# A change to a kernel

A Trainium2 kernel in raw Bass. Each change is traced through the code before it is run; then its result is given, and at the end why.

## The inputs

The reference program's inputs, by name, type and shape:

~~~text
x: float32 [3125, 256]
src: int32 [50000]
dst: int32 [50000]
edge_type_16: int32 [50000]
edge_weight1: float32 [50000, 1]
L0_gnn_w1: float32 [16, 128, 2, 2]
L0_gnn_loop_w1: float32 [256, 256]
L0_gnn_b1: float32 [256]
L0_gnn_w2: float32 [16, 128, 2, 2]
L0_gnn_loop_w2: float32 [256, 256]
L0_gnn_b2: float32 [256]
L0_ffn_Wr: float32 [256, 8]
L0_ffn_br: float32 [8]
L0_ffn_W1: float32 [8, 256, 256]
L0_ffn_b1: float32 [8, 256]
L0_ffn_g1: float32 [8, 256]
L0_ffn_be1: float32 [8, 256]
L0_ffn_m1: float32 [8, 256]
L0_ffn_v1: float32 [8, 256]
L0_ffn_W2: float32 [8, 256, 256]
L0_ffn_b2: float32 [8, 256]
L0_ffn_g2: float32 [8, 256]
L0_ffn_be2: float32 [8, 256]
L0_ffn_m2: float32 [8, 256]
L0_ffn_v2: float32 [8, 256]
L0_ffn_Wo: float32 [8, 256, 256]
L0_ffn_bo: float32 [8, 256]
L1_gnn_W1: float32 [256, 256]
L1_gnn_b1: float32 [256]
L1_gnn_W2: float32 [256, 256]
L1_gnn_att_src: float32 [256]
L1_gnn_att_dst: float32 [256]
L1_gnn_b2: float32 [256]
L1_ffn_Wr: float32 [256, 8]
L1_ffn_br: float32 [8]
L1_ffn_W1: float32 [8, 256, 512]
L1_ffn_b1: float32 [8, 512]
L1_ffn_W2: float32 [8, 512, 256]
L1_ffn_b2: float32 [8, 256]
L1_ffn_gamma: float32 [256]
L1_ffn_beta: float32 [256]
L2_gnn_W_self: float32 [256, 256]
L2_gnn_W_neigh: float32 [256, 256]
L2_ffn_Wg: float32 [256, 8]
L2_ffn_bg: float32 [8]
L2_ffn_W1: float32 [8, 256, 1024]
L2_ffn_b1: float32 [8, 1024]
L2_ffn_W2: float32 [8, 1024, 256]
L2_ffn_b2: float32 [8, 256]
L3_gnn_W1: float32 [256, 256]
L3_gnn_a1_src: float32 [4, 64]
L3_gnn_a1_dst: float32 [4, 64]
L3_gnn_b1: float32 [256]
L3_gnn_ln_g: float32 [256]
L3_gnn_ln_b: float32 [256]
L3_gnn_W2: float32 [256, 256]
L3_gnn_a2_src: float32 [1, 256]
L3_gnn_a2_dst: float32 [1, 256]
L3_gnn_b2: float32 [256]
L3_ffn_attention_mask: float32 [8, 1, 1, 256]
L3_ffn_wr: float32 [256, 1]
L3_ffn_br: float32 [1]
L3_ffn_w1: float32 [256, 1024]
L3_ffn_b1: float32 [1024]
L3_ffn_w2: float32 [1024, 256]
L3_ffn_b2: float32 [256]
~~~

## The kernel

This version passes the check below. Parts that the changes do not touch are left out, as marked.

~~~python
from contextlib import ExitStack
import numpy as np
import concourse.bass as bass
from concourse import mybir
ALU = mybir.AluOpType
ACT = mybir.ActivationFunctionType
AX = mybir.AxisListType.X
F32 = mybir.dt.float32
BF16 = mybir.dt.bfloat16
I32 = mybir.dt.int32
U32 = mybir.dt.uint32
F16 = mybir.dt.float16
U16 = mybir.dt.uint16
P = 128
D = 256
DC = D // P
N = 3125
NPT = 125
NT = N // NPT
NPAD = NT * P
E = 50000
EC = 392
R = 16
# ... lines 24 to 28 left out
UN = 5
GW = UN * NPT
# ... lines 31 to 33 left out
BIG = float(2 ** 100)
MAXK = 32
TB = 256
NB_X = 32
# ... lines 38 to 42 left out
    def __init__(self, eng, sem):
        self.eng, self.sem, self.n = eng, sem, 0
# ... lines 45 to 53 left out
def hold(eng, sem, count):
    eng.wait_ge(sem, count)
    eng.sem_inc(Net.passed[eng.engine], 1)
def start(eng, *sems):
    for sem in sems:
# ... lines 59 to 62 left out
    def __init__(self, eng, sem, i, per):
        self.eng, self.sem, self.i, self.per, self.n = eng, sem, i, per, 0
# ... lines 65 to 76 left out
    def __init__(self, nc, tag):
        self.nc, self.tag, self.ctx, self.sems = nc, tag, ExitStack(), []
# ... lines 79 to 84 left out
            def _(sp):
                for sem in self.sems:
                    sp.sem_clear(sem)
    def sb(self, name, shape, dt=F32):
        return self.ctx.enter_context(self.nc.sbuf_tensor(f"{self.tag}_{name}", shape, dt))
    def sem(self, name):
        self.sems.append(self.ctx.enter_context(self.nc.semaphore(f"{self.tag}_{name}")))
        return self.sems[-1]
    def by_rows(self, name, n):
        return [Net.ctx.enter_context(self.nc.semaphore(f"{self.tag}_{name}{h}")) for h in range(n)]
# ... lines 95 to 105 left out
class EdgeInput:
    NAMES = ("dst", "src", "edge_type_16", "edge_weight1")
    def __init__(self, K, scope):
        nc = K.nc
        self.K = K
        self.s_filled = [Net.ctx.enter_context(nc.semaphore(f"filled{i}")) for i in range(4)]
        self.s_loaded = [Net.ctx.enter_context(nc.semaphore(f"edges_in{i}")) for i in range(4)]
        self.dst_i, self.src_i, self.et_i, self.w = self.tiles = [
            scope.enter_context(nc.sbuf_tensor(f"edges_{n}", [P, EC], F32 if n == "edge_weight1" else I32)) for n in self.NAMES]
# ... lines 115 to 133 left out
        block = ph.block()
        @block.gpsimd
        def _(pool):
            pool.iota(irow[:, :], [[1, P]], base=0, channel_multiplier=0).then_inc(iota_done, 1)
            pool.iota(icol[:, :], [[0, 1]], base=0, channel_multiplier=1).then_inc(iota_done, 1)
            pool.wait_ge(iota_done, 2)
            pool.memset(K.x[96:P, :, :], 0.0).then_inc(K.x_cleared, 1)
# ... lines 141 to 155 left out
        def _(sp):
            edges.load(sp, (0, 2))
        @block.scalar
        def _(act):
            edges.load(act, (1, 3))
# ... lines 161 to 164 left out
        step, sums, iota_done = ph.sem("step"), ph.sem("sums"), ph.sem("iota_done")
# ... lines 166 to 177 left out
        block = ph.block()
# ... lines 179 to 194 left out
        def _(pool):
            pool.iota(ecol_i[:, :], [[1, EC]], base=0, channel_multiplier=0).then_inc(iota_done, 1)
            pool.iota(bnum_i[:, :], [[1, NT]], base=0, channel_multiplier=0).then_inc(iota_done, 1)
        @block.scalar
        def _(act):
            for t in range(NT):
                act.wait_ge(s_pick, t + 1)
                act.copy(rowtot[:, t:t + 1], scan(t)[:, EC - 1:EC]).then_inc(s_total, 1)
        @block.tensor
        def _(pe):
            pe.wait_ge(s_total, NT)
            pe.matmul(ps_tot, K.ones[:, :], rowtot[:, :], start=True, stop=True).then_inc(sums, 1)
            pe.matmul(ps_before, K.before[:, :], rowtot[:, :], start=True, stop=True).then_inc(sums, 1)
# ... lines 208 to 285 left out
        step, loaded, taken = ph.sem("step"), ph.sem("loaded"), ph.sem("taken")
# ... lines 287 to 289 left out
        block = ph.block()
# ... lines 291 to 306 left out
        def _(sp):
            slots = K.rec_dram[0:KT * P, :].rearrange("(p k) c -> p k c", p=P)
            sp.dma_start(rec_sb[:, :, :], slots).then_inc(loaded, 16)
# ... lines 310 to 312 left out
class RelationInput:
    QR = 32
    def __init__(self, K, w_name, loop_name, pre_bias, post_bias, scope):
        nc = K.nc
        QR = self.QR
        self.K, self.names = K, (w_name, loop_name, pre_bias, post_bias)
        self.s_loaded, self.s_step = (Net.ctx.enter_context(nc.semaphore(n)) for n in ("relation_in", "relation_step"))
        def sb(name, shape, dt=F32):
            return scope.enter_context(nc.sbuf_tensor(f"relation_{name}", shape, dt))
# ... lines 322 to 328 left out
        with self.K.nc.allow_non_contiguous_dma(reason="small weights by block rows"):
# ... lines 330 to 335 left out
        K, QR = self.K, self.QR
# ... lines 337 to 351 left out
def relation_tables(K, tag, given, pre):
# ... lines 353 to 356 left out
    with Phase(nc, tag) as ph:
        step, s_late = ph.sem("step"), ph.sem("late")
        s_pre, s_tr, s_xt, s_mm, s_loop = ph.sem("pre"), ph.sem("tr"), ph.sem("xt"), ph.sem("mm"), ph.sem("loop")
# ... lines 360 to 363 left out
        SLOTS = 3
        held = K.x[:, 0:SLOTS * UN, :].rearrange("p (s u) d -> p s u d", u=UN)
        xin, xt = ph.sb("xin", [P, UN, D]), ph.sb("xt", [P, UN, DC, P])
        stage = ph.sb("stage", [P, UN, R, DC, P])
        block = ph.block()
# ... lines 369 to 395 left out
        def _(pool):
            pool.wait_ge(given.s_loaded, 80)
            for g in range(NT // UN):
                pool.wait_ge(s_x[g], 16)
                for u in range(UN):
                    here = held[0:NPT, g % SLOTS, u, :]
                    pool.tensor_tensor(here, here, given.late[0:NPT, :], ALU.add).then_inc(s_late, 1)
# ... lines 403 to 473 left out
def first_tables(K, tag, w_name, loop_name, scatter):
    nc = K.nc
    SLOTS, PARTS = 4, 7
# ... lines 477 to 482 left out
        s_tr, s_xt, s_mm, s_out = (ph.sem(n) for n in ("tr", "xt", "mm", "out"))
# ... lines 484 to 487 left out
        stage = ph.sb("stage", [P, SLOTS, R, D // 2, 2])
# ... lines 489 to 493 left out
        block = ph.block()
# ... lines 495 to 514 left out
        def _(pool):
            pool.iota(kt_i[:, :], [[1, KT]], base=0, channel_multiplier=0).then_inc(s_counted, 1)
            for j in range(EC):
                pool.indirect_dma_start(K.rec_dram, bass.IndirectOffsetOnAxis(addr[:, j:j + 1], 0),
                                        rec[:, j, :], None).then_inc(scattered[j % 2], 16)
# ... lines 520 to 603 left out
def edge_sum_cells(K, tag, table, rows, weights, first, many, head=None, tail=None, stored=None):
# ... lines 605 to 608 left out
    with Phase(nc, tag) as ph:
        s_zeroed, s_hot, s_mm, s_free = (ph.sem(n) for n in ("zeroed", "hot", "mm", "free"))
        s_one, s_out, moved = (ph.sem(n) for n in ("one", "out", "moved"))
        late = stored is not None
        stored = stored if late else ph.sem("stored")
# ... lines 614 to 622 left out
        stage = K.staged[:, 0:many * GW].rearrange("p (s t n) -> p s t n", t=UN, n=NPT)
        block = ph.block()
# ... lines 625 to 668 left out
        def _(act):
# ... lines 670 to 676 left out
            for t in range(NT):
# ... lines 678 to 692 left out
                act.copy(sums(side), zero[:, 0:D]).then_inc(s_free, 1)
        @block.sync
        def _(sp):
            if head is not None:
                head(sp)
            for g in range(NT // UN):
                sp.wait_ge(s_out, (g + 1) * UN * outs)
                sp.dma_start(K.cells[g, first:first + many].rearrange("s p n -> p s n"),
                             stage[:, :, :, :].rearrange("p s t n -> p s (t n)")).then_inc(stored, 16)
            if not late:
                sp.wait_ge(stored, NT // UN * 16)
        @block.tensor
        def _(pe):
            pe.sem_inc(s_mm, 1)
            pe.sem_inc(s_free, 2)
            pe.wait_ge(s_zeroed, 2 * outs)
            with pe.Fori(0, NG // RING) as i:
                for b in range(RING):
                    tiles = [nc.values_load(K.tile_of[0:1, bass.ds(i * (RING * G) + (b * G + u), 1)], engines=[pe.engine],
# ... lines 712 to 714 left out
                    for q, tile in enumerate(tiles):
                        side = tile % 2
                        hold(pe, s_free, tile + 1)
                        for u in range(q * PAIR, q * PAIR + PAIR):
                            for j in range(whole):
                                pe.matmul(K.ps[:, bass.ds(side * 4 + j, 1), 0:BW].rearrange("p a n -> p (a n)"), hot_src[:, b, u, :],
                                          hot_cell[:, b, u, j * BW:(j + 1) * BW], start=False, stop=True, skip_group_check=True)
                            if rest:
                                pe.matmul(K.ps[:, bass.ds(side * 4 + 3, 1), D:D + rest * NPT].rearrange("p a n -> p (a n)"),
                                          hot_src[:, b, u, :], hot_cell[:, b, u, whole * BW:many * NPT],
# ... lines 725 to 757 stand in the diff
            with act.Fori(0, NT // UN) as g:
                for s in range(NT):
                    c, b = g * NT + s, s % UN
                    hold(act, loaded[b], (g * UN + s // UN + 1) * 16)
                    hold(act, s_mm, c + 1)
                    act.copy(wide[:, b, :], cell[:, b, :]).then_inc(s_wide, 1)
# ... lines 764 to 799 stand in the diff
            pe.sem_inc(s_flip, 1)
# ... lines 801 to 819 stand in the diff
    heads, src_name, dst_name = scores if scores is not None else (0, None, None)
    wide = cols if gates is not None else D * len(w_names)
    full = wide + 2 * heads
    products = bool(w_names)
    LAG, XB, YB = 3, 2 * UN, UN
    with Phase(nc, tag) as ph:
        loaded, s_stats, s_aggr, s_var, s_rstd, s_inv = (ph.sem(n) for n in ("loaded", "stats", "aggr", "var", "rstd", "inv"))
        s_half, s_pre, s_tr, s_xt, s_mm = (ph.sem(n) for n in ("half", "pre", "tr", "xt", "mm"))
        s_post, s_apost, s_ppost, s_w, s_exp, s_sum = (ph.sem(n) for n in ("post", "apost", "ppost", "w", "exp", "sum"))
        step = ph.sem("step")
        if given_in is None:
            w_sb = ph.sb("w", [P, DC, max(full, 1)])
            vec = {n: ph.sb(f"vec_{n}", [P, c]) for n, c in vectors}
        else:
            w_sb, vec, loaded = given_in.w, given_in.vec, given_in.s_loaded
        s_formed = ph.sem("formed")
        stats, mv = ph.sb("stats", [P, NT, 6]), ph.sb("mv", [P, NT, 2])
        tools = Net()
        tools.vec, tools.mv, tools.s_exp, tools.s_sum, tools.s_half = vec, mv, s_exp, s_sum, s_half
# ... lines 839 to 848 left out
        block = ph.block()
# ... lines 850 to 974 left out
            def _(pool):
                keep(pool, s_formed)
        if has_pool:
            @block.gpsimd
            def _(pool):
                for t in range(NT):
                    pool.wait_ge(s_apost, t + 1)
                    pool_post(pool, t, tools).then_inc(s_ppost, 1)
# ... lines 983 to 1016 left out
        loaded, s_stats, s_aggr, s_var, s_rstd, s_inv = (ph.sem(n) for n in ("loaded", "stats", "aggr", "var", "rstd", "inv"))
        s_pre, s_tr, s_xt, s_y, s_kept, s_best = (ph.sem(n) for n in ("pre", "tr", "xt", "y", "kept", "best"))
        s_post, s_own, s_wide, s_mm, s_out, step = (ph.sem(n) for n in ("post", "own", "wide", "mm", "out", "step"))
# ... lines 1020 to 1024 left out
        cell, wide = ph.sb("cell", [P, CB, GW], U16), ph.sb("wide", [P, CB, GW])
        block = ph.block()
# ... lines 1027 to 1030 left out
        def _(sp):
            for n, name in enumerate((neigh_name, own_name)):
                sp.dma_start(w_sb[:, :, n * D:(n + 1) * D], K.inp[name].rearrange("(c p) n -> p c n", p=P)).then_inc(loaded, 16)
            for c in range(NB):
                if c >= CB:
                    sp.wait_ge(s_wide, c - CB + 1)
                sp.dma_start(cell[:, c % CB, :], K.cells[c // NT, c % NT, :, :]).then_inc(cell_in[c % CB], 16)
# ... lines 1038 to 1086 left out
        def _(pool):
            for t in range(NT):
                pool.wait_ge(s_kept, t + 1)
                pool.tensor_tensor(K.x[:, t, :], K.x[:, t, :], y[:, t % YB, D:2 * D], ALU.add).then_inc(s_own, 1)
# ... lines 1091 to 1100 left out
            def keep(t):
                act.wait_ge(s_y, t + 1)
                if t >= YB:
                    act.wait_ge(s_post, t - YB + 1)
                    act.wait_ge(s_own, t - YB + 1)
                act.copy(y[:, t % YB, :], ps_y(t)).then_inc(s_kept, 1)
# ... lines 1107 to 1171 left out
def normed(K):
    def pre(dve, i, tiles, row, tools):
        return [dve.tensor_scalar(row(t), K.x[:, t, :], tools.mv[:, t, 0:1], tools.mv[:, t, 1:2], ALU.subtract, ALU.mult)
                for t in tiles]
    return pre
class SoftmaxGates:
    exp = True
    def __init__(self, K, bias_name):
        self.K, self.bias_name = K, bias_name
# ... lines 1181 to 1186 left out
    def final(self, dve, link, ps, tools):
        logits, top = tools.logits[:, :, :], tools.top[:, :, 0]
        wide = [P, NT, 8]
# ... lines 1190 to 1194 left out
class TopTwoGates:
    exp = True
    def __init__(self, K, bias_name):
        self.K, self.bias_name = K, bias_name
# ... lines 1199 to 1208 left out
    def final(self, dve, link, ps, tools):
        logits, marked, top = tools.logits[:, :, :], tools.marked[:, :, :], tools.top[:, :, 0]
        wide = [P, NT, 8]
        dve.tensor_tensor(logits, logits, top.unsqueeze(2).to_broadcast(wide), ALU.subtract).then_inc(tools.s_sum, 1)
# ... lines 1213 to 1217 left out
class TokenWeights:
    exp = False
    def __init__(self, K, bias_name):
        self.K, self.bias_name = K, bias_name
# ... lines 1222 to 1226 left out
class ExpertInput:
    NE = 8
    ORDER = ["b1", "g1", "be1", "m1", "v1", "b2", "g2", "be2", "m2", "v2"]
    def __init__(self, K, scope):
        nc = K.nc
        self.K = K
        self.s_consts = Net.ctx.enter_context(nc.semaphore("expert_consts"))
        self.s_w = [Net.ctx.enter_context(nc.semaphore(f"expert_w{b}")) for b in range(2)]
        def sb(name, shape):
            return scope.enter_context(nc.sbuf_tensor(f"expert_{name}", shape, F32))
        self.w1, self.w2, self.wo = (sb(n, [P, 2, DC, D]) for n in ("w1", "w2", "wo"))
        self.bo, self.raw, self.raw2 = sb("bo", [P, self.NE, D]), sb("raw", [P, P]), sb("raw2", [32, P])
    def first(self, sp):
        ES = self.NE * DC
        for i, n in enumerate(self.ORDER):
            rows = self.K.inp[f"L0_ffn_{n}"].rearrange("e (c p) -> (e c) p", p=P)
            dst = self.raw[i * ES:(i + 1) * ES, :] if i < 8 else self.raw2[(i - 8) * ES:(i - 7) * ES, :]
            sp.dma_start(dst, rows).then_inc(self.s_consts, 16)
        sp.dma_start(self.bo[:, :, :].rearrange("p e d -> p (e d)"),
                     self.K.inp["L0_ffn_bo"].rearrange("e d -> (e d)").partition_broadcast(P)).then_inc(self.s_consts, 16)
# ... lines 1247 to 1253 stand in the diff
    HF = CH // 2
    with Phase(nc, tag) as ph:
        prep, turned = ph.sem("prep"), ph.sem("turned")
        consts, w_in = given.s_consts, given.s_w
        s_one, s_h1, s_two, s_h2, s_out, s_add = (ph.sem(n) for n in ("one", "h1", "two", "h2", "out", "add"))
        s_bias, s_root = ph.sem("bias"), ph.sem("root")
        w1, w2, wo, bo, raw, raw2 = given.w1, given.w2, given.wo, given.bo, given.raw, given.raw2
# ... lines 1261 to 1264 left out
        block = ph.block()
        ES = NE * DC
        B = {n: cst[:, i, :, :] for i, n in enumerate(given.ORDER)}
# ... lines 1268 to 1272 left out
        def _(sp):
            with sp.Fori(0, NE // 2 - 1) as eo:
                for b in range(2):
                    ahead(sp, s_out, eo * (2 * NT) + (b + 1) * NT)
# ... lines 1277 to 1282 stand in the diff
            link = Chain(dve, prep)
            dve.wait_ge(turned, 2)
            flat = cst[:, :, :, :].rearrange("p a e c -> p (a e c)")
            link(dve.tensor_copy(flat[:, 0:8 * ES], K.ps[:, 0, 0:P]))
# ... lines 1287 to 1296 left out
            with dve.Fori(0, NE) as e:
                with dve.Fori(0, NCH) as ch:
# ... lines 1299 to 1373 left out
def ones_of(K, heads):
    f = D // heads
    return K.acc[:, :, 0:heads * (f + 1)].rearrange("p t (h f) -> p t h f", h=heads)[:, :, :, f]
def attention_rows(K, heads):
    f = D // heads
    def act_post(act, t, ps, tools):
        return act.copy(heads_of(K.acc[:, t, :], heads)[:, :, 0:f], ps[:, 0:D].rearrange("p (h f) -> p h f", h=heads))
    return act_post
class AttentionInput:
    CELLS, MASKS = 3, 3
    def __init__(self, K, tag, scope):
        nc = K.nc
# ... lines 1386 to 1393 stand in the diff
    def cell_in(self, sp, i):
        b, g, q = i % self.CELLS, i // UN % (NT // UN), i % UN
        sp.dma_start(self.cell[:, b, 0:UN * GW].rearrange("p (s n) -> p s n", n=GW),
                     self.K.cells[g, q * UN:(q + 1) * UN].rearrange("s p n -> p s n")).then_inc(self.s_cell[b], 16)
    def first(self, sp):
        for n in range(self.MASKS):
            self.mask_in(sp, n)
        for i in range(self.CELLS):
            self.cell_in(sp, i)
def dense_attention(K, tag, given, heads, loops, bias_name, relu=False, to_aux=False):
# ... lines 1404 to 1407 left out
    RB, CB3, MB = 4, given.CELLS, given.MASKS
# ... lines 1409 to 1415 left out
    with Phase(nc, tag) as ph:
        s_cell, s_mask, cell, masks = given.s_cell, given.s_mask, given.cell, given.masks
        s_row, s_rowed, s_max, s_top, s_wide, s_rows = (ph.sem(n) for n in ("row", "rowed", "max", "top", "wide", "rows"))
        s_z, s_w, s_e, s_p, s_mm, s_out = (ph.sem(n) for n in ("z", "w", "e", "p", "mm", "out"))
# ... lines 1420 to 1422 left out
        if across:
            s_turned, s_back, turned = ph.sem("turned"), ph.sem("back"), ph.sb("turned", [P, GW])
        rows = ph.sb("rows", [P, 2, 2, GW])
# ... lines 1426 to 1433 left out
        sums = K.xt[:, :, :].rearrange("p c n -> p (c n)").rearrange("p (t d) -> p t d", d=D)
        block = ph.block()
# ... lines 1436 to 1697 left out
def add_mean(K, tag):
    nc = K.nc
    with Phase(nc, tag) as ph:
        step = ph.sem("step")
        weight = ph.sb("weight", [P, NT])
        block = ph.block()
        @block.vector
        def _(dve):
            link = Chain(dve, step)
            sums = K.acc[:, :, 0:D]
            link(dve.tensor_scalar(weight[:, :], K.degree[:, :], 1.0, None, ALU.max))
# ... lines 1709 to 1724 stand in the diff
            for t in range(NT):
                mm = pe.matmul(K.ps[0:NPT, 0, t:t + 1], wide[:, t // UN, t % UN * NPT:(t % UN + 1) * NPT], K.ones[0:NT, 0:1],
                               start=True, stop=True)
            mm.then_inc(s_mm, 1)
        @block.vector
        def _(dve):
            dve.wait_ge(loaded, 16)
            dve.tensor_copy(wide[:, :, :], totals[:, :, :]).then_inc(s_wide, 1)
# ... lines 1733 to 1739 left out
        def _(act):
            act.wait_ge(a, 2)
            act.sqrt(K.dinv[:, :], K.dinv[:, :]).then_inc(b, 1)
def wide_experts(K, tag, turns, pairs, HC, act, load, target):
# ... lines 1744 to 1755 left out
        block = ph.block()
# ... lines 1757 to 1759 left out
        def _(sp):
            with sp.Fori(0, turns) as eo:
                for b in range(pairs):
                    ahead(sp, s_add, eo * (pairs * NT))
                    with nc.allow_non_contiguous_dma(reason="biases by partitions"):
                        load(sp, eo, b, w1[:, b, :, :], w2[:, b, :, :], b1[:, b, :], b2[:, b, :], w_in[b])
# ... lines 1766 to 1823 left out
    def __init__(self, K, scope):
        self.K = K
        self.cols = NB_X * TB * D // P // self.PIECES
        self.s_filled, self.s_zeroed = (Net.ctx.enter_context(K.nc.semaphore(n)) for n in ("zero_filled", "zero_stored"))
        self.zero = scope.enter_context(K.nc.sbuf_tensor("zero_rows", [P, self.cols], F32))
    def fill(self, dve):
        dve.memset(self.zero[:, :], 0.0).then_inc(self.s_filled, 1)
    def first(self, sp):
        sp.wait_ge(self.s_filled, 1)
        cells = self.K.sorted_x[0:NB_X * TB, :].rearrange("(p r) d -> p (r d)", p=P).rearrange(
            "p (k c) -> p k c", k=self.PIECES)
        for i in range(self.PIECES):
            sp.dma_start(cells[:, i, :], self.zero[:, :]).then_inc(self.s_zeroed, 16)
def route_tokens(K, tag, zeroing):
    nc = K.nc
    NE = 8
# ... lines 1840 to 1847 left out
        blocks_i, blocks, ends, first = ph.sb("blocks_i", [P, NE], I32), *(ph.sb(n, [P, NE]) for n in ("blocks", "ends", "first"))
        s12, to = ph.sb("s12", [P, 2, NT]), ph.sb("to", [P, 2, NT])
# ... lines 1850 to 1852 left out
        block = ph.block()
# ... lines 1854 to 1856 left out
        def _(pe):
            pe.wait_ge(s_mask, 1)
            pe.matmul(ps_before, K.before[:, :], flat(mask), start=True, stop=True).then_inc(counted, 1)
            pe.matmul(ps_tot, K.ones[:, :], flat(mask), start=True, stop=True).then_inc(counted, 1)
# ... lines 1861 to 1920 left out
def sorted_experts(K, tag, load, act, HC):
    nc = K.nc
    QT = TB // P
    with Phase(nc, tag) as ph:
        w_in, x_in = ([ph.sem(f"{n}{b}") for b in range(2)] for n in ("w_in", "x_in"))
        s_tr, s_xt, s_one, s_h, s_out, s_y, s_free = (ph.sem(n) for n in ("tr", "xt", "one", "h", "out", "y", "free"))
        stored = ph.by_rows("stored", 1)[0]
# ... lines 1928 to 1931 left out
        block = ph.block()
# ... lines 1933 to 1935 left out
        rows = K.sorted_x[0:NB_X * TB, :].rearrange("(n q p) d -> n p q d", q=QT, p=P)
# ... lines 1937 to 2030 left out
def combine_experts(K, tag):
    nc = K.nc
    SLOTS = 10
    with Phase(nc, tag) as ph:
        s_add, s_first = ph.sem("add"), ph.sem("first")
        gathered = ph.by_rows("gathered", SLOTS)
        rows_in = ph.sb("rows_in", [P, SLOTS, 2, D])
        block = ph.block()
        @block.gpsimd
        def _(pool):
            for t in range(NT):
                if t >= SLOTS:
                    pool.wait_ge(s_add, t - SLOTS + 1)
                for i in range(2):
                    pool.indirect_dma_start(rows_in[:, t % SLOTS, i, :], None, K.sorted_y,
                                            bass.IndirectOffsetOnAxis(K.slots[:, i, t:t + 1], 0)).then_inc(gathered[t % SLOTS], 16)
        @block.vector
        def _(dve):
            for t in range(NT):
                dve.wait_ge(gathered[t % SLOTS], (t // SLOTS + 1) * 32)
                dve.scalar_tensor_tensor(out=K.x[:, t, :], in0=rows_in[:, t % SLOTS, 0, :], scalar=K.slot_gate[:, 0, t:t + 1],
                                         in1=K.x[:, t, :], op0=ALU.mult, op1=ALU.add).then_inc(s_first, 1)
                dve.wait_ge(s_first, t + 1)
                dve.scalar_tensor_tensor(out=K.x[:, t, :], in0=rows_in[:, t % SLOTS, 1, :], scalar=K.slot_gate[:, 1, t:t + 1],
                                         in1=K.x[:, t, :], op0=ALU.mult, op1=ALU.add).then_inc(s_add, 1)
def route_two(K, tag):
    nc = K.nc
    NE, CAP = 8, float(-(-N * 5 // (4 * 8)))
    with Phase(nc, tag) as ph:
        loaded, step, s_logits, s_in, s_exp = (ph.sem(n) for n in ("loaded", "step", "logits", "in", "exp"))
# ... lines 2061 to 2065 left out
        block = ph.block()
        @block.sync
        def _(sp):
            sp.dma_start(wr[:, :, :], K.inp["L1_ffn_Wr"].rearrange("(c p) e -> p c e", p=P)).then_inc(loaded, 16)
            sp.dma_start(br[:, :], K.inp["L1_ffn_br"].partition_broadcast(P)).then_inc(loaded, 16)
        @block.tensor
        def _(pe):
            pe.wait_ge(loaded, 32)
            pe.wait_ge(s_total, 1)
            for c in range(DC):
                mm = pe.matmul(K.ps[:, 0, 0:NE], total[:, c:c + 1].to_broadcast([P, P]), wr[:, c, :], start=c == 0, stop=c == DC - 1)
            mm.then_inc(s_logits, 1)
        @block.scalar
        def _(sc):
            for i, a in enumerate((p[:, :], p[:, :], pair[:, 1:2])):
                sc.wait_ge(s_in, i + 1)
                sc.activation(a, a, ACT.Exp).then_inc(s_exp, 1)
# ... lines 2083 to 2115 left out
        loaded, s_stats, s_aggr, s_var, s_rstd = (ph.sem(n) for n in ("loaded", "stats", "aggr", "var", "rstd"))
# ... lines 2117 to 2119 left out
        block = ph.block()
        @block.sync
        def _(sp):
            sp.dma_start(gamma[:, :], K.inp[gamma_name].partition_broadcast(P)).then_inc(loaded, 16)
            sp.dma_start(beta[:, :], K.inp[beta_name].partition_broadcast(P)).then_inc(loaded, 16)
        @block.scalar
        def _(act):
            for i in range(NB):
                act.wait_ge(s_var, i + 1)
                act.sqrt(mv[:, i * UN:(i + 1) * UN, 1], mv[:, i * UN:(i + 1) * UN, 1]).then_inc(s_rstd, 1)
# ... lines 2130 to 2171 left out
        s_top, s_tops, s_tie, s_ties, s_gate, stored = (ph.sem(n) for n in ("top", "tops", "tie", "ties", "gate", "stored"))
# ... lines 2173 to 2175 left out
        diag, rows = ph.sb("diag", [P, NT, NPT]), ph.sb("rows", [P, N])
# ... lines 2177 to 2179 left out
        tie, before, total, one = (ph.sb(n, [P, NT]) for n in ("tie", "tie_before", "tie_total", "one"))
        ones = ph.sb("ones_row", [P, N], BF16)
        block = ph.block()
# ... lines 2183 to 2203 left out
        def _(pool):
            for t in range(NT):
                pool.tensor_tensor(K.x[:, t, :], K.x[:, t, :], K.aux[:, t, :], ALU.add).then_inc(s_own, 1)
# ... lines 2207 to 2325 left out
def relations(K, rel_rows, pre_hidden):
    spare = K.x[:, :, :].rearrange("p t d -> p (t d)")
    K.staged = spare.bitcast(U16)[:, 0:(NT - SPLIT) * GW]
    K.columns = spare.bitcast(F16)[:, 8200:8200 + CROWS * CPITCH].rearrange("p (r n) -> p r n", r=CROWS)
    K.src_part, K.cell = spare[:, 4920:4920 + KT], spare[:, 5360:5360 + KT]
    edge_rows(K)
    K.cells_stored = Net.ctx.enter_context(K.nc.semaphore("cells_stored"))
    with ExitStack() as scope:
        given = RelationInput(K, "L0_gnn_w2", "L0_gnn_loop_w2", "L0_gnn_b1", "L0_gnn_b2", scope)
# ... lines 2335 to 2337 left out
def build(nc, inp, out):
    K = Net()
    K.nc, K.inp = nc, inp
    ctx = ExitStack()
    with ctx:
        def sb(name, shape, dt=F32):
            return ctx.enter_context(nc.sbuf_tensor(name, shape, dt))
        Net.ctx = ctx
        Net.passed = {e.engine: ctx.enter_context(nc.semaphore(f"passed_{name}")) for name, e in (
            ("sp", nc.sync), ("act", nc.scalar), ("pe", nc.tensor), ("dve", nc.vector), ("pool", nc.gpsimd))}
        K.ps = ctx.enter_context(nc.psum_tensor("ps", [P, 8, 512], F32))
        K.x = sb("x_nodes", [P, NT, D])
        K.acc = sb("acc", [P, NT, TW])
        K.loop_out = K.aux = sb("aux", [P, NT, D])
        K.row_f, K.row_b = sb("row_f", [P, P]), sb("row_b", [P, P], BF16)
        K.col_f = sb("col_f", [P, 1])
        K.ident, K.ident_b = sb("ident", [P, P]), sb("ident_b", [P, P], BF16)
        K.before, K.ones = sb("before", [P, P]), sb("ones", [P, P])
        K.degree = sb("degree", [P, NT])
        K.cells = nc.dram_tensor("cells", [NT // UN, NT, P, GW], U16).ap()
        K.masks = nc.dram_tensor("masks", [NT, P, N], BF16).ap()
        K.rec_dram = nc.dram_tensor("rec_dram", [KT * P + EC, 4], F32).ap()
        K.rel_table = nc.dram_tensor("rel_table", [NPAD, R, D], F32).ap()
        K.dinv = sb("dinv", [P, NT])
        rel_rows = K.rel_table.rearrange("n r f -> (n r) f")
        K.x_cleared, K.x_loaded = ctx.enter_context(nc.semaphore("x_cleared")), ctx.enter_context(nc.semaphore("x_loaded"))
# ... lines 2364 to 2367 left out
        with ExitStack() as edges:
# ... lines 2369 to 2371 left out
            K.ends = edges.enter_context(nc.sbuf_tensor("ends", [P, NT], F32))
            with ExitStack() as scope:
                rec = scope.enter_context(nc.sbuf_tensor("rec", [P, EC, 4], F32))
                addr = scope.enter_context(nc.sbuf_tensor("addr", [P, EC], I32))
                with ExitStack() as given:
                    given_edges = EdgeInput(K, given)
# ... lines 2378 to 2381 left out
        K.xt = sb("xt_nodes", [P, DC, NPAD])
        K.gate = sb("gate", [P, NT, 8])
        def summed(dve, i):
            t = slice(i * UN, (i + 1) * UN)
            return dve.tensor_tensor(K.aux[:, t, :], K.acc[:, t, 0:D], K.aux[:, t, :], ALU.add)
        def summed_rows(dve, i, tiles, row, tools):
            return [dve.tensor_scalar(row(t), K.aux[:, t, :], tools.mv[:, t, 0:1], tools.mv[:, t, 1:2], ALU.subtract, ALU.mult)
                    for t in tiles]
        def keep_sums(pool, s_formed):
            pool.wait_ge(K.cells_stored, NT // UN * 16)
            for i in range(NT // UN):
                t = slice(i * UN, (i + 1) * UN)
                pool.wait_ge(s_formed, i + 1)
                pool.tensor_copy(K.x[:, t, :], K.aux[:, t, :])
        with ExitStack() as scope:
# ... lines 2397 to 2423 stand in the diff
        route_two(K, "route1")
        def load_picked(sp, eo, b, w1, w2, b1, b2, sem):
            e = nc.values_load(K.pick[0:1, b:b + 1], engines=[sp.engine], min_val=0, max_val=7)
            one = bass.ds(e, 1)
            sp.dma_start(w1, K.inp["L1_ffn_W1"][one, :, :].rearrange("a (c p) n -> p (a c) n", p=P)).then_inc(sem, 16)
            sp.dma_start(w2, K.inp["L1_ffn_W2"][one, :, :].rearrange("a (c p) n -> p (a c) n", p=P)).then_inc(sem, 16)
            sp.dma_start(b1, K.inp["L1_ffn_b1"][one, :].rearrange("a (c p) -> p (a c)", p=P)).then_inc(sem, 16)
            sp.dma_start(b2, K.inp["L1_ffn_b2"][one, :].to_broadcast([P, D])).then_inc(sem, 16)
        wide_experts(K, "ffn1", 1, 2, 4, ACT.Gelu, load_picked, K.aux)
# ... lines 2433 to 2437 left out
        K.sorted_x = nc.dram_tensor("sorted_x", [NB_X * TB + 2 * NPAD, D], F32).ap()
        K.sorted_y = nc.dram_tensor("sorted_y", [NB_X * TB, D], F32).ap()
        def load_expert(sp, e, w1, w2, b1, b2, sem):
            one = bass.ds(e, 1)
            sp.dma_start(w1, K.inp["L2_ffn_W1"][one, :, :].rearrange("a (c p) n -> p (a c) n", p=P)).then_inc(sem, 16)
            sp.dma_start(w2, K.inp["L2_ffn_W2"][one, :, :].rearrange("a (c p) n -> p (a c) n", p=P)).then_inc(sem, 16)
            sp.dma_start(b1, K.inp["L2_ffn_b1"][one, :].rearrange("a (c p) -> p (a c)", p=P)).then_inc(sem, 16)
            sp.dma_start(b2, K.inp["L2_ffn_b2"][one, :].to_broadcast([P, D])).then_inc(sem, 16)
# ... lines 2446 to 2453 left out
        with ExitStack() as scope:
            given = AttentionInput(K, "att2", scope)
            node_pass(K, "gat2", ["L3_gnn_W1"], [("L3_gnn_a1_src", D), ("L3_gnn_a1_dst", D)], normed(K),
                      norm=lambda t: K.x[:, t, :], act_post=attention_rows(K, 4), scores=(4, "L3_gnn_a1_src", "L3_gnn_a1_dst"),
                      early=given.first, ones_cols=ones_of(K, 4))
# ... lines 2459 to 2466 left out
        with ExitStack() as scope:
            given = AttentionInput(K, "att3", scope)
            node_pass(K, "gat3", ["L3_gnn_W2"], [(f"L3_gnn_{v}", D) for v in ("ln_g", "ln_b", "a2_src", "a2_dst")],
                      mid_norm, norm=lambda t: K.aux[:, t, :], act_post=attention_rows(K, 1),
                      scores=(1, "L3_gnn_a2_src", "L3_gnn_a2_dst"), relu=True, early=given.first, ones_cols=ones_of(K, 1))
# ... lines 2472 to 2477 left out
def kernel(**inputs):
# ... lines 2479 to 2483 left out
    arrays, inp = {}, {}
# ... lines 2485 to 2494 left out
~~~

## The check

Each version is built for the chip and then run in the instruction-level simulator with its race detector on. The run must end, and the outputs must be finite and agree with the reference within bounds. A version can fail by a data race, a semaphore race, a deadlock, NaN or inf, wrong values, a read of memory that it has not written, or a refusal by the build. The simulator fills memory that was never written with NaN and refuses most reads of bytes that still belong to an earlier tile. The race detector takes semaphore waits and drains, with what follows from them, as order. Queue order serves between TensorE's matmuls and transposes, except in the row-tile case below; on another engine it does not order a compute instruction's write after an earlier compute instruction's read, whatever the distance. It also counts as data races, when nothing orders them, two engines on one PSUM bank and 32-partition quadrant, reads included; two matmuls from different row tiles of one tiling mode into one bank and quadrant; and two Pool instructions in which different Q7 cores both read or both write the same 16 partitions, the cores being counted from each operand's start partition. A wait on an engine's compute instruction covers its earlier compute instructions. Most reads of SBUF or PSUM bytes last written under another tensor's name are refused, padding included.

## Change 1, to the kernel above

~~~diff
--- before.py
+++ after.py
@@ -725,33 +725,56 @@
                                           start=False, stop=True, skip_group_check=True)
                             pe.matmul(K.ps[:, bass.ds(side * 4 + 3, 1), 0:D].rearrange("p a n -> p (a n)"), hot[:, b, u, :],
                                       rows_in[:, b, u, :], start=False, stop=True, skip_group_check=True).then_inc(s_mm, 1)
-def dense_sum(K, tag, rows, masks=False):
+class SumInput:
+    def __init__(self, K, scope):
+        self.K = K
+        self.s_loaded = [Net.ctx.enter_context(K.nc.semaphore(f"sum_cell{b}")) for b in range(UN)]
+        self.cell = scope.enter_context(K.nc.sbuf_tensor("sum_cell", [P, UN, GW], U16))
+    def first(self, sp):
+        for s in range(UN):
+            sp.dma_start(self.cell[:, s, :], self.K.cells[0, s]).then_inc(self.s_loaded[s], 16)
+class PassInput:
+    def __init__(self, K, tag, w_names, vectors, full, scope):
+        nc = K.nc
+        self.K, self.w_names, self.vectors = K, w_names, vectors
+        self.s_loaded = Net.ctx.enter_context(nc.semaphore(f"{tag}_in"))
+        self.w = scope.enter_context(nc.sbuf_tensor(f"{tag}_w", [P, DC, full], F32))
+        self.vec = {n: scope.enter_context(nc.sbuf_tensor(f"{tag}_vec_{n}", [P, c], F32)) for n, c in vectors}
+    def load(self, sp):
+        for n, name in enumerate(self.w_names):
+            sp.dma_start(self.w[:, :, n * D:(n + 1) * D],
+                         self.K.inp[name].rearrange("(c p) n -> p c n", p=P)).then_inc(self.s_loaded, 16)
+        for name, c in self.vectors:
+            v = self.K.inp[name]
+            v = v.rearrange("h f -> (h f)") if len(v.shape) == 2 else v
+            sp.dma_start(self.vec[name][:, :], v.partition_broadcast(P)).then_inc(self.s_loaded, 16)
+def dense_sum(K, tag, rows, given, held, early):
     nc = K.nc
     with Phase(nc, tag) as ph:
         s_wide, s_mm, s_out, s_bits, s_tr, s_flip = (ph.sem(n) for n in ("wide", "mm", "out", "bits", "tr", "flip"))
-        loaded = [ph.sem(f"loaded{b}") for b in range(UN)]
-        s_room, stored = ph.sem("room"), ph.by_rows("stored", 1)[0]
-        cell = ph.sb("cell", [P, UN, GW], U16)
+        loaded, cell = given.s_loaded, given.cell
+        s_room, stored = ph.sem("room"), K.masks_stored
         wide = ph.sb("wide", [P, UN, GW])
-        if masks:
-            bits = ph.sb("bits", [P, UN, GW], BF16)
-            stage = ph.sb("stage", [P, UN, UN, GW], BF16)
+        bits = ph.sb("bits", [P, UN, GW], BF16)
+        stage = held[:, 0:UN * UN * GW].bitcast(BF16).rearrange("p (q u n) -> p q u n", q=UN, u=UN)
         block = ph.block()
         KB = NPT + 1
         def ps_mask(s):
             return K.ps[0:NPT, 5 + s % 3, :].bitcast(BF16)[:, 0:UN * P].rearrange("p (t n) -> p t n", n=P)
         @block.sync
         def _(sp):
-            sp.sem_inc(s_wide, UN)
-            if masks:
-                sp.sem_inc(s_bits, UN)
-            with sp.Fori(0, NT // UN) as g:
+            early(sp)
+            def refill(g, s, cells):
+                c, b = g * NT + s, s % UN
+                hold(sp, s_wide, c + 1)
+                hold(sp, s_bits, c + 1)
+                sp.dma_start(cell[:, b, :], cells).then_inc(loaded[b], 16)
+            with sp.Fori(0, NT // UN - 1) as g:
                 for s in range(NT):
-                    c, b = g * NT + s, s % UN
-                    hold(sp, s_wide, c + 1)
-                    if masks:
-                        hold(sp, s_bits, c + 1)
-                    sp.dma_start(cell[:, b, :], K.cells[bass.ds(g, 1), s, :, :].rearrange("a p n -> p (a n)")).then_inc(loaded[b], 16)
+                    n = s + UN
+                    refill(g, s, K.cells[bass.ds(g + n // NT, 1), n % NT, :, :].rearrange("a p n -> p (a n)"))
+            for s in range(NT - UN):
+                refill(NT // UN - 1, s, K.cells[NT // UN - 1, s + UN])
         @block.scalar
         def _(act):
             act.sem_inc(s_mm, UN)
@@ -764,36 +787,36 @@
                 for u in range(UN):
                     hold(act, s_mm, (g + 1) * NT + UN)
                     act.copy(K.acc[0:NPT, g * UN + u, 0:D], K.ps[0:NPT, u, 0:D]).then_inc(s_out, 1)
-        if masks:
-            @block.vector
-            def _(dve):
-                dve.sem_inc(s_tr, UN)
-                def flip(c, s):
-                    hold(dve, s_tr, c + 1 + UN)
-                    dve.tensor_scalar(stage[0:NPT, s // UN, :, (s % UN) * NPT:(s % UN + 1) * NPT], ps_mask(s)[:, :, 0:NPT],
-                                      -1.0, BIG, ALU.add, ALU.mult).then_inc(s_flip, 1)
-                with dve.Fori(0, NT // UN) as g:
-                    for s in range(NT + 1):
-                        c = g * NT + s
-                        if s < NT:
-                            b = s % UN
-                            hold(dve, loaded[b], (g * UN + s // UN + 1) * 16)
-                            hold(dve, s_tr, c + 1)
-                            dve.tensor_scalar(bits[0:KB, b, :], cell[0:KB, b, :], 1.0, None, ALU.min).then_inc(s_bits, 1)
-                        if s > 0:
-                            if (s - 1) % UN == 0:
-                                hold(dve, s_room, g * UN + (s - 1) // UN + 1)
-                            flip(g * NT + s - 1, s - 1)
-            @block.gpsimd
-            def _(pool):
-                pool.sem_inc(s_room, UN)
-                with pool.Fori(0, NT // UN) as g:
-                    for q in range(UN):
-                        hold(pool, s_flip, g * NT + (q + 1) * UN + 1)
-                        pool.dma_start(K.masks[bass.ds(g * UN, UN), 0:NPT, q * GW:(q + 1) * GW].rearrange("t p n -> p t n"),
-                                       stage[0:NPT, q, :, :]).then_inc(stored, 16)
-                        hold(pool, stored, (g * UN + q + 1) * 16)
-                        pool.sem_inc(s_room, 1)
+        @block.vector
+        def _(dve):
+            dve.sem_inc(s_tr, UN)
+            def flip(c, s):
+                hold(dve, s_tr, c + 1 + UN)
+                dve.tensor_scalar(stage[0:NPT, s // UN, :, (s % UN) * NPT:(s % UN + 1) * NPT], ps_mask(s)[:, :, 0:NPT],
+                                  -1.0, BIG, ALU.add, ALU.mult).then_inc(s_flip, 1)
+            with dve.Fori(0, NT // UN) as g:
+                for s in range(NT + 1):
+                    c = g * NT + s
+                    if s < NT:
+                        b = s % UN
+                        hold(dve, loaded[b], (g * UN + s // UN + 1) * 16)
+                        hold(dve, s_tr, c + 1)
+                        dve.tensor_scalar(bits[0:KB, b, :], cell[0:KB, b, :], 1.0, None, ALU.min).then_inc(s_bits, 1)
+                    if s > 0:
+                        if (s - 1) % UN == 0:
+                            hold(dve, s_room, g * UN + (s - 1) // UN + 1)
+                        flip(g * NT + s - 1, s - 1)
+        @block.gpsimd
+        def _(pool):
+            pool.sem_inc(s_room, UN - 1)
+            with pool.Fori(0, NT // UN) as g:
+                for q in range(UN):
+                    hold(pool, s_flip, g * NT + (q + 1) * UN + 1)
+                    pool.dma_start(K.masks[bass.ds(g * UN, UN), 0:NPT, q * GW:(q + 1) * GW].rearrange("t p n -> p t n"),
+                                   stage[0:NPT, q, :, :]).then_inc(stored, 16)
+                    if q > 0:
+                        hold(pool, stored, (g * UN + q) * 16)
+                        pool.sem_inc(s_room, 2 if q == 1 else 1)
         @block.tensor
         def _(pe):
             pe.sem_inc(s_out, 1)
@@ -801,19 +824,18 @@
             with pe.Fori(0, NT // UN) as g:
                 for s in range(NT):
                     c, b = g * NT + s, s % UN
-                    hold(pe, s_wide, c + 1 + UN)
+                    hold(pe, s_wide, c + 1)
                     if s == 0:
                         hold(pe, s_out, g * UN + 1)
                     for u in range(UN):
                         mm = pe.matmul(K.ps[0:NPT, u, 0:D], wide[0:NPT, b, u * NPT:(u + 1) * NPT], rows[0:NPT, s, :],
                                        start=s == 0, stop=s == NT - 1)
                     mm.then_inc(s_mm, 1)
-                    if masks:
-                        hold(pe, s_bits, c + 1 + UN)
-                        hold(pe, s_flip, c - 1 if s > 2 else c + 1)
-                        for u in range(UN):
-                            mm = pe.transpose(ps_mask(s)[:, u, 0:KB], bits[0:KB, b, u * NPT:(u + 1) * NPT], K.ident_b[0:KB, 0:KB])
-                        mm.then_inc(s_tr, 1)
+                    hold(pe, s_bits, c + 1)
+                    hold(pe, s_flip, c - 1 if s > 2 else c + 1)
+                    for u in range(UN):
+                        mm = pe.transpose(ps_mask(s)[:, u, 0:KB], bits[0:KB, b, u * NPT:(u + 1) * NPT], K.ident_b[0:KB, 0:KB])
+                    mm.then_inc(s_tr, 1)
 def node_pass(K, tag, w_names, vectors, pre, norm=None, post=None, act_post=None, pool_post=None, keep_xt=False,
               keep_xn=False, gates=None, cols=0, scores=None, relu=False, early=None, prepare=None, ones_cols=None, given_in=None, form=None, keep=None):
     nc = K.nc
@@ -1247,7 +1269,7 @@
         for b in range(2):
             for name, w in (("W1", self.w1), ("W2", self.w2), ("Wo", self.wo)):
                 sp.dma_start(w[:, b, :, :], self.K.inp[f"L0_ffn_{name}"][b].rearrange("(c p) n -> p c n", p=P)).then_inc(self.s_w[b], 16)
-def dense_experts(K, tag, given):
+def dense_experts(K, tag, given, tail):
     nc = K.nc
     NE = given.NE
     CH = UN * P
@@ -1277,6 +1299,7 @@
                     for name, w in (("W1", w1), ("W2", w2), ("Wo", wo)):
                         sp.dma_start(w[:, b, :, :], K.inp[f"L0_ffn_{name}"][bass.ds(eo * 2 + (b + 2), 1), :, :].rearrange(
                             "a (c p) n -> p (a c) n", p=P)).then_inc(w_in[b], 16)
+            tail(sp)
         @block.vector
         def _(dve):
             start(dve, s_add, s_bias)
@@ -1386,8 +1409,10 @@
         self.K = K
         self.s_cell, self.s_mask = ([Net.ctx.enter_context(nc.semaphore(f"{tag}_{n}{b}")) for b in range(many)]
                                     for n, many in (("cell", self.CELLS), ("mask", self.MASKS)))
-        self.cell = scope.enter_context(nc.sbuf_tensor(f"{tag}_cell", [P, self.CELLS, UN * GW + 1], U16))
-        self.masks = scope.enter_context(nc.sbuf_tensor(f"{tag}_masks", [P, self.MASKS, N + 1], BF16))
+        cells, masks = self.CELLS * (UN * GW + 1), self.MASKS * (N + 1)
+        self.held = scope.enter_context(nc.sbuf_tensor(f"{tag}_held", [P, cells + masks], U16))
+        self.cell = self.held[:, 0:cells].rearrange("p (b n) -> p b n", b=self.CELLS)
+        self.masks = self.held[:, cells:cells + masks].bitcast(BF16).rearrange("p (b n) -> p b n", b=self.MASKS)
     def mask_in(self, sp, n):
         b = n % self.MASKS
         sp.dma_start(self.masks[0:NPT, b, 0:N], self.K.masks[n % NT, 0:NPT, :]).then_inc(self.s_mask[b], 16)
@@ -1709,16 +1734,20 @@
             link(dve.reciprocal(weight[:, :], weight[:, :]))
             link(dve.tensor_tensor(sums, sums, weight[:, :].unsqueeze(2).to_broadcast([P, NT, D]), ALU.mult))
             dve.tensor_tensor(K.x[:, :, :], K.x[:, :, :], sums, ALU.add)
-def degree_roots(K):
+class DegreeInput:
+    def __init__(self, K, scope):
+        self.K = K
+        self.s_loaded = Net.ctx.enter_context(K.nc.semaphore("degrees_in"))
+        self.totals = scope.enter_context(K.nc.sbuf_tensor("degree_totals", [NT, NT // UN, GW], U16))
+    def load(self, sp):
+        sp.dma_start(self.totals[:, :, :], self.K.cells[:, :, P - 1, :].rearrange("g s n -> s g n")).then_inc(self.s_loaded, 16)
+def degree_roots(K, given):
     nc = K.nc
     with Phase(K.nc, "dinv") as ph:
-        a, b, loaded, s_wide, s_mm = (ph.sem(n) for n in ("a", "b", "loaded", "wide", "mm"))
-        totals = ph.sb("totals", [NT, NT // UN, GW], U16)
+        a, b, s_wide, s_mm = (ph.sem(n) for n in ("a", "b", "wide", "mm"))
+        loaded, totals = given.s_loaded, given.totals
         wide = ph.sb("wide", [NT, NT // UN, GW])
         block = ph.block()
-        @block.sync
-        def _(sp):
-            sp.dma_start(totals[:, :, :], K.cells[:, :, P - 1, :].rearrange("g s n -> s g n")).then_inc(loaded, 16)
         @block.tensor
         def _(pe):
             pe.wait_ge(s_wide, 1)
@@ -2397,27 +2426,37 @@
             given = ExpertInput(K, scope)
             node_pass(K, "prep0", ["L0_ffn_Wr"], [("L0_ffn_br", 8)], summed_rows, norm=lambda t: K.aux[:, t, :],
                       keep_xt=True, gates=SoftmaxGates(K, "L0_ffn_br"), cols=8, early=given.first, form=summed, keep=keep_sums)
-            dense_experts(K, "experts0", given)
+            degrees = DegreeInput(K, scope)
+            dense_experts(K, "experts0", given, degrees.load)
+            degree_roots(K, degrees)
         K.score = sb("score", [P, NT, 8])
         K.score_src, K.score_dst = K.score[:, :, 0:4], K.score[:, :, 4:8]
-        degree_roots(K)
         def scaled(dve, link, i, ps_y, s_mm, s_post, tools):
             for t in range(i * UN, (i + 1) * UN):
                 dve.wait_ge(s_mm, t + 1)
                 dve.tensor_scalar(K.aux[:, t, :], ps_y(t), K.dinv[:, t:t + 1], None, ALU.mult).then_inc(s_post, 1)
-        node_pass(K, "gcn", ["L1_gnn_W1"], [], normed(K), norm=lambda t: K.x[:, t, :], post=scaled)
-        dense_sum(K, "sum3", K.aux, masks=True)
+        K.masks_stored = ctx.enter_context(nc.semaphore("masks_stored"))
         def gcn_out(dve, i, tiles, row, tools):
             for t in tiles:
                 dve.tensor_tensor(row(t), K.acc[:, t, 0:D], K.aux[:, t, :], ALU.add).then_inc(tools.s_half, 1)
             dve.wait_ge(tools.s_half, (i + 1) * UN)
             return [dve.scalar_tensor_tensor(out=row(t), in0=row(t), scalar=K.dinv[:, t:t + 1], in1=tools.vec["L1_gnn_b1"][:, :],
                                              op0=ALU.mult, op1=ALU.add) for t in tiles]
+        gat1_w, gat1_vectors = ["L1_gnn_W2"], [("L1_gnn_b1", D), ("L1_gnn_att_src", D), ("L1_gnn_att_dst", D)]
         with ExitStack() as scope:
             given = AttentionInput(K, "att1", scope)
-            node_pass(K, "gat1", ["L1_gnn_W2"], [("L1_gnn_b1", D), ("L1_gnn_att_src", D), ("L1_gnn_att_dst", D)],
-                      gcn_out, act_post=attention_rows(K, 1), scores=(1, "L1_gnn_att_src", "L1_gnn_att_dst"), relu=True,
-                      early=given.first, ones_cols=ones_of(K, 1))
+            with ExitStack() as early:
+                pass_in = PassInput(K, "gat1_early", gat1_w, gat1_vectors, D + 2, early)
+                with ExitStack() as sums:
+                    sum_in = SumInput(K, sums)
+                    node_pass(K, "gcn", ["L1_gnn_W1"], [], normed(K), norm=lambda t: K.x[:, t, :], post=scaled, early=sum_in.first)
+                    dense_sum(K, "sum3", K.aux, sum_in, given.held, pass_in.load)
+                def masks_kept(sp):
+                    sp.wait_ge(K.masks_stored, NT * 16)
+                    given.first(sp)
+                node_pass(K, "gat1", gat1_w, gat1_vectors, gcn_out, act_post=attention_rows(K, 1),
+                          scores=(1, "L1_gnn_att_src", "L1_gnn_att_dst"), relu=True, early=masks_kept,
+                          ones_cols=ones_of(K, 1), given_in=pass_in)
             dense_attention(K, "att1", given, 1, NT, "L1_gnn_b2", relu=True)
         K.pick = sb("pick", [P, 2], I32)
         node_pass(K, "prep1", [], [], normed(K), norm=lambda t: K.x[:, t, :], keep_xt=True, keep_xn=True)
~~~

### Trace

1. The diff, hunk by hunk.
   - `SumInput`: five `sum_cell{b}` semaphores, cell tile [128, 5, 625] U16, `first` loads cells 0 to 4.
   - `PassInput`: weights and vectors of gat1 with one semaphore.
   - `dense_sum`: `loaded` and `cell` come from `given`; `stage` becomes a view of `held`; `stored` becomes `K.masks_stored`; the primes of `s_wide` and `s_bits` go; `sp` refills five cells ahead; Pool starts `s_room` at 4 and waits for stores one behind; PE's two thresholds drop by UN.
   - `dense_experts`: `tail(sp)` is called at the end.
   - `AttentionInput`: one tile `held`, cut into `cell` and `masks`.
   - `degree_roots`: the load moves into `DegreeInput`.
   - `build`: new scopes, `masks_kept`, and gat1 with `given_in`.

2. Cell refill. `first` puts +16 on each of the five semaphores. `refill(g, s, ...)` with c = g*25+s waits `s_wide >= c+1` and `s_bits >= c+1`, so both readers of chunk c have finished before chunk c+5 lands in slot s%5. g=0, s=0: source cells[0,5], slot 0. g=0, s=20: n=25, source cells[1,0], slot 0. The dynamic loop ends at g=3, s=24 with cells[4,4]. The tail runs s=0..19 and loads cells[4,5..24]. The total is 5+100+20 = 125 chunks. Readers wait `loaded[b] >= (g*UN + s//UN + 1)*16`. At c=5 that is 32 on slot 0, met by the prefetch and one refill. Only one load per slot semaphore is in flight, because the next waits on copies made after the previous load. This part closes.

3. Thresholds on PE. `s_wide` and `s_bits` no longer carry the prime of 5, and PE waits `c+1` on each. ScalarE's copy into `wide` still waits `s_mm >= c+1` with prime 5, so slot reuse follows chunk c-5's matmul. VectorE's `bits` write waits `s_tr >= c+1` with prime 5, in the same way. The removed primes match the removed offsets.

4. Stage view. `held` has 3*3126 + 3*3126 = 18756 U16 elements. The stage needs 5*5*625 = 15625 two-byte elements, so it fits; it crosses the cell/mask boundary at 9378. The name under which the bytes are written and read is the same tensor. Masks start at byte 18756, a multiple of 4, so BF16 access is element aligned as the Trainium skill's SBUF page asks.

5. Reuse of `stage` by the attention input. Could `given.first` overwrite a stage row still being stored? `masks_kept` waits `sp.wait_ge(K.masks_stored, NT * 16)` = 400. There are 5*5 = 25 stores of 16, so 400 needs every increment of every store. That wait is unambiguous and also covers the DRAM reads of `K.masks`.

6. `s_room` counting. VectorE waits `g*5 + q + 1` before filling slot q. The prime is 4, so g=0, q=0..3 pass. Pool at q=0 issues store 0 with no wait. At q=1 it issues store 1, waits `stored >= 16`, then adds 2, giving 6: slot 4 (need 5) and slot 0 for g=1 (need 6). q=2, 3, 4 give 7, 8, 9. At g=1, q=1 it waits (5+1)*16 = 96 and reaches 11; slot 4 of g=1 needs 10. Last trip: g=4, q=4 waits 24*16 = 384 and `s_room` ends at 29, while VectorE's last need is 25. VectorE never waits for a release that Pool can only give later, so there is no deadlock.

7. What does `hold(pool, stored, (g * UN + q) * 16)` prove? The before version waited for `(g*UN + q + 1)*16` after each store, so only one store was outstanding and the count was unique. Now, at g=0, q=1, stores 0 and 1 have both been issued with `.then_inc(stored, 16)` on the same semaphore, and the wait asks for 16. Store 1's issue waits only for `s_flip >= 11`, which says nothing about store 0's completion. The DMA page of the Trainium skill says a DMA's 16 comes as separate +1 writes from engines that finish independently, and that two DMAs in flight on one semaphore can satisfy an earlier threshold before the earlier transfer has landed. For example, 15 increments of store 0 and one of store 1 give 16.

8. Does queue order rescue it? Both stores go through Pool's queue. The strongly ordered increment orders only one engine's own writes, and nothing orders the 16 engines against each other. So engine 3's share of store 0 may still be unread when the count is 16. Pool then adds 2 to `s_room`, reaching 6, and VectorE at g=1, q=0 may rewrite `stage[..., 0, ...]`. Middle trip: at g=1, q=1, stores 4, 5 and 6 can be in flight against 96. q=2 at g=0 waits 32 with store 2 issued. The ambiguity recurs in every group. The printed code elsewhere keeps one semaphore per slot (`gathered[t % SLOTS]`, `cell_in[c % CB]`) or waits for a full total. No line here closes this.

9. Degree load. `degrees.load` runs in the experts phase, reading `K.cells` row 127. `keep_sums` in prep0 waits `cells_stored` earlier, a phase before. `degree_roots` has VectorE `wait_ge(loaded, 16)`, which needs the single DMA's full count. Totals take 6250 bytes and the phase's `wide` 12500; the sum with unseen expert tiles cannot be formed.

10. `PassInput`. `w` is [128, 2, 258], matching full = 256 + 2. `load` gives 4*16 = 64 in `sum3`; the consumer's wait is in left-out lines. `sum3` now holds 37512 (held) + 5136 (pass) + 6250 + 12500 + 6250, about 67.6 KB, against 56.25 KB before; the printed persistent tiles are near 105 KB, so it fits.

11. Weighing. The refill, the primes, the view and the moved degree load all close. The Pool store wait does not: a threshold of 16k while store k (counted from 0) is already issued on the same semaphore can be met by different increments. This is met at g=0, q=1 of `sum3` and is structural. The overwritten stage is a possible data race that follows from it, but the ambiguous wait itself comes first. The forecast is a semaphore race on `masks_stored`.

Verdict before the run: it fails with a semaphore race (chance of passing: 9 in 100).

### Result

The version failed with a semaphore race.

~~~text
SemaphoreRace: Pool (I-16247) waits for semaphore $242 masks_stored >= 16, which can be met by Pool (I-16232) (incremented it to 16) and also by Pool (I-16241) (incremented it to 32): on hardware the wait may pass after either.
~~~

## Trying a fix

Steps 7 and 8 found this fault. At g=0, q=1 the Pool wait I-16247 asks `masks_stored` for 16 after stores I-16232 (16) and I-16241 (32) were both issued. Neighbouring stores need separate semaphores, and `masks_kept` needs both full totals.

~~~diff
--- before.py
+++ after.py
@@ -809,13 +809,13 @@
         @block.gpsimd
         def _(pool):
-            pool.sem_inc(s_room, UN - 1)
-            with pool.Fori(0, NT // UN) as g:
-                for q in range(UN):
-                    hold(pool, s_flip, g * NT + (q + 1) * UN + 1)
-                    pool.dma_start(K.masks[bass.ds(g * UN, UN), 0:NPT, q * GW:(q + 1) * GW].rearrange("t p n -> p t n"),
-                                   stage[0:NPT, q, :, :]).then_inc(stored, 16)
-                    if q > 0:
-                        hold(pool, stored, (g * UN + q) * 16)
-                        pool.sem_inc(s_room, 2 if q == 1 else 1)
+            pool.sem_inc(s_room, UN)
+            for k in range(NT):
+                g, q = k // UN, k % UN
+                hold(pool, s_flip, (k + 1) * UN + 1)
+                pool.dma_start(K.masks[g * UN:(g + 1) * UN, 0:NPT, q * GW:(q + 1) * GW].rearrange("t p n -> p t n"),
+                               stage[0:NPT, q, :, :]).then_inc(stored[k % 2], 16)
+                if k > 0:
+                    hold(pool, stored[(k - 1) % 2], ((k - 1) // 2 + 1) * 16)
+                    pool.sem_inc(s_room, 1)
         @block.tensor
         def _(pe):
@@ -2436,5 +2436,5 @@
                 dve.wait_ge(s_mm, t + 1)
                 dve.tensor_scalar(K.aux[:, t, :], ps_y(t), K.dinv[:, t:t + 1], None, ALU.mult).then_inc(s_post, 1)
-        K.masks_stored = ctx.enter_context(nc.semaphore("masks_stored"))
+        K.masks_stored = [ctx.enter_context(nc.semaphore(f"masks_stored{h}")) for h in range(2)]
         def gcn_out(dve, i, tiles, row, tools):
             for t in tiles:
@@ -2453,5 +2453,6 @@
                     dense_sum(K, "sum3", K.aux, sum_in, given.held, pass_in.load)
                 def masks_kept(sp):
-                    sp.wait_ge(K.masks_stored, NT * 16)
+                    sp.wait_ge(K.masks_stored[0], (NT + 1) // 2 * 16)
+                    sp.wait_ge(K.masks_stored[1], NT // 2 * 16)
                     given.first(sp)
                 node_pass(K, "gat1", gat1_w, gat1_vectors, gcn_out, act_post=attention_rows(K, 1),
~~~

Store k+1 reuses the semaphore of store k-1 only after Pool has waited for store k-1's full count, so each threshold has one meaning. The final waits are 13*16 = 208 and 12*16 = 192. `s_room` starts at 5, gains 24 and ends at 29; VectorE needs 25. The unrolled Pool loop lets parity be static. One more lasting semaphore could exceed the limit, and a later phase may hide another fault, but neither looks likely. Chance of passing: 79 in 100.

The patched version passed the check.

The run confirms, in the simulator and not on a chip, that the patched version passes; the semaphore limit held too. The patch cures the fault: the two semaphores have one store each in flight, so a store still overlaps the next. `s_room` now starts at 5 and gains 1 for each of the first 24 stores once it has landed. Separate semaphores were not the only cure: a wait for each store's full count before the next is issued, as before the change, would also remove the race, but without the overlap. Given up are Pool's dynamic loop, unrolled into 25 stores, and one more lasting semaphore. The printed code shows no other place to mend.

## Why change 1 failed

The deciding rule is in the Trainium skill's page on DMA bandwidth and descriptors: the increments of one DMA come from engines that finish independently, so a count that two DMAs in flight share, short of their full total, does not tell which of them has landed. Before the change each store was waited for before the next was issued. A chip is exposed too: VectorE may rewrite slot 0 of `stage` while store 0 still reads it (not run).

The trace in hindsight. Step 7 decided it, and step 8 rightly denied that queue order helps. The overwrite named there as a consequence is absent from the patched version, because a slot is released only after an unambiguous wait. The pass of the patched version settles, for the simulator, the doubts about the refill, the view and space. Step 9's open space sum, step 10's consumer wait and its "near 105 KB" (`TW` is not printed) rested on left-out lines.

To carry over. When a change lets a DMA wait lag behind the issue on a shared semaphore, list the DMAs already issued at each wait: unless the threshold counts all of them, or those it leaves out were issued only after the counted ones had landed, or each in-flight slot has its own semaphore, the wait does not prove that the older one has finished.
